# A change to a kernel

A Trainium2 kernel in raw Bass. Each change is traced through the code before it is run; then its result is given, and at the end why.

## The inputs

From the reference program:

~~~python
kernel_name = 'mk_xattn_ffn_d4_seqx_r8_e6ba6d'
~~~

The reference program's inputs, by name, type and shape:

~~~text
x: float32 [4, 256, 128]
ctx_1024: float32 [4, 512, 128]
mask_BxS2_bk0: bool [4, 512]
mask_1x1xSxS2_bk0: bool [1, 1, 256, 512]
mask_BxS2_bf1: bool [4, 512]
L0_xattn_g1: float32 [128]
L0_xattn_b1: float32 [128]
L0_xattn_g2: float32 [128]
L0_xattn_b2: float32 [128]
L0_xattn_Wq: float32 [128, 1024]
L0_xattn_Wkv: float32 [128, 2048]
L0_xattn_Wout: float32 [1024, 128]
L0_ffn_Wg: float32 [128, 8]
L0_ffn_Ws1: float32 [128, 256]
L0_ffn_Ws3: float32 [128, 256]
L0_ffn_Ws2: float32 [256, 128]
L0_ffn_We1: float32 [8, 128, 256]
L0_ffn_We3: float32 [8, 128, 256]
L0_ffn_We2: float32 [8, 256, 128]
L1_xattn_Wq: float32 [128, 128]
L1_xattn_Wk: float32 [128, 128]
L1_xattn_Wv: float32 [128, 128]
L1_xattn_Wo: float32 [128, 128]
L1_xattn_bo: float32 [128]
L1_ffn_routing_W: float32 [8, 128]
L1_ffn_expert_bias: float32 [8]
L1_ffn_sW1: float32 [128, 64]
L1_ffn_sb1: float32 [64]
L1_ffn_sW2: float32 [64, 128]
L1_ffn_sb2: float32 [128]
L1_ffn_rW1: float32 [8, 128, 64]
L1_ffn_rb1: float32 [8, 64]
L1_ffn_rW2: float32 [8, 64, 128]
L1_ffn_rb2: float32 [8, 128]
L2_xattn_Wq: float32 [128, 128]
L2_ffn_W1: float32 [8, 128, 512]
L2_ffn_b1: float32 [8, 512]
L2_ffn_W2: float32 [8, 512, 128]
L2_ffn_b2: float32 [8, 128]
L2_ffn_gate_W: float32 [128, 8]
L2_ffn_shared_W: float32 [128, 128]
L2_ffn_shared_b: float32 [128]
L2_ffn_gamma: float32 [128]
L2_ffn_beta: float32 [128]
L3_xattn_Wq: float32 [128, 128]
L3_xattn_bq: float32 [128]
L3_xattn_Wk: float32 [128, 128]
L3_xattn_bk: float32 [128]
L3_xattn_Wv: float32 [128, 128]
L3_xattn_bv: float32 [128]
L3_xattn_Wo: float32 [128, 128]
L3_xattn_bo: float32 [128]
L3_ffn_gate_w: float32 [128, 4]
L3_ffn_gate_b: float32 [4]
L3_ffn_sw1: float32 [2, 128, 512]
L3_ffn_sb1: float32 [2, 512]
L3_ffn_sw2: float32 [2, 512, 128]
L3_ffn_sb2: float32 [2, 128]
L3_ffn_rw1: float32 [4, 128, 512]
L3_ffn_rb1: float32 [4, 512]
L3_ffn_rw2: float32 [4, 512, 128]
L3_ffn_rb2: float32 [4, 128]
~~~

## The kernel

This version passes the check below. Parts that the changes do not touch are left out, as marked.

~~~python
import math
from contextlib import ExitStack
import concourse.bass as bass
from concourse import mybir
ALU = mybir.AluOpType
ACT = mybir.ActivationFunctionType
F32 = mybir.dt.float32
F32R = mybir.dt.float32r
U8 = mybir.dt.uint8
AX_X = mybir.AxisListType.X
AX_XY = mybir.AxisListType.XY
P = 128
D = 128
EPS = 1e-5
FAR = 1e30
NEVER = 3.0e38
HEADS = 16
MOE = {
# ... lines 19 to 25 left out
def build(nc, a, out):
    B, S, _ = a["x"].shape
    S2 = a["ctx_1024"].shape[1]
    NT, CT = S // P, S2 // P
    KV0 = S2 + S
    HALF = HEADS // 2
    ATT = {
# ... lines 33 to 36 left out
    with ExitStack() as ctx:
        def sb(name, shape, dt=F32):
            return ctx.enter_context(nc.sbuf_tensor(name, shape, dt))
        wq0 = sb("wq0", [P, 1024])
# ... lines 41 to 66 left out
        ident = sb("ident", [P, P])
        rowmask = sb("rowmask", [P, 2 + HEADS])
# ... lines 69 to 71 left out
        bias1 = sb("bias1", [P, NT, S2])
        bias2 = sb("bias2", [P, NT, S])
        mask1_u8 = sb("mask1_u8", [P, NT, S2], U8)
        tok = sb("tok", [P, 2, CT + NT, D])
        X = tok[:, :, CT:CT + NT, :]
        xin = sb("xin", [P, 2, NT, D])
        nrm = sb("nrm", [P, CT + NT, D])
        stats = sb("stats", [P, CT + NT, 6])
        mv = sb("mv", [P, CT + NT, 2])
        var_eps = sb("var_eps", [P, CT + NT])
        rstd = sb("rstd", [P, CT + NT])
        ctxT = sb("ctxT", [P, 2, S2])
        kvT = sb("kvT", [P, KV0])
        xnT = sb("xnT", [P, 2, S])
        mask_u8 = sb("mask_u8", [P, 2, 2, S2], U8)
        bias0 = sb("bias0", [P, KV0])
        bias3 = bias0[:, 0:S2]
        with nc.sbuf_tensor("keysT", [P, HALF, KV0], F32) as keysT, \
                nc.sbuf_tensor("qm", [P, HEADS, S], F32) as qm:
            pass
# ... lines 92 to 102 stand in the diff
        linv_wide = sb("linv_wide", [P, 2, NT, P])
        o_raw = sb("o_raw", [P, 2, S])
        oT = sb("oT", [P, HALF, S])
        hT = keysT[:, 0:4, 0:512].rearrange("p a (b c) -> p a b c", b=2)
        act_tmp = prob[:, :, 0:S]
        logit = sb("logit", [P, NT, 8])
        top8 = sb("top8", [P, NT, 8])
        cut = sb("cut", [P, NT, 8])
# ... lines 111 to 114 left out
        combT = sb("combT", [16, S])
# ... lines 116 to 121 left out
        ps = ctx.enter_context(nc.psum_tensor("ps", [P, 8, 512], F32))
# ... lines 123 to 130 left out
        names = ["bv_wide", "bv_out", "bo3", "stats", "rstd", "normed", "xT", "xnT", "x_done", "vals_zeroed", "big0_loaded", "big2_loaded", "big3_loaded", "dve_step", "pool_step", "stored", "ended"]
        for t in PHASES:
            if t[0] == "a":
                names += [t + "_" + n for n in ("proj", "ev_dve", "ev_act", "qproj", "qm", "scores", "biased", "exped",
                                                "turned", "pt_dve", "y")]
                if t != "a2":
                    names += [t + "_" + n for n in ("pt_act", "av", "o_raw", "linv", "r", "oT",
                                                    "qm_act")]
            else:
                names += [t + "_" + n for n in ("logits", "logit", "r_act", "comb", "up", "act", "down", "y_used")]
                names += ["f0_h"] if t == "f0" else [t + "_" + n for n in ("combT", "combT_sb", "b2", "r_mid")]
        names += ["f1_r_pool", "f2_sh", "f2_gl", "f2_e_stats", "f2_e_rstd"]
        s = {n: sem(n) for n in names}
        nums = sorted(x.num for x in s.values())
        assert nums == list(range(nums[0], nums[0] + len(nums)))
# ... lines 146 to 158 stand in the diff
        def before(t, r, name):
            once = {"stats": NT, "rstd": 1, "normed": NT, "xT": NT, "xnT": 1, "x_done": NT}[name]
            more = {"stats": CT + NT, "rstd": 1, "normed": CT + NT, "xT": CT, "xnT": 1}.get(name, 0)
            return once * nth(t, r) + more * min(nth(t, r), 2)
        def since(t, r, name):
            if r == 0:
                return 0
            if t == "a2":
                return {"proj": 1 + NT, "scores": NT, "biased": NT, "exped": NT, "turned": NT, "pt_dve": NT,
                        "y": NT}.get(name, 1)
            if t[0] == "a":
                nj, nch, units = len(proj_jobs(t)), HEADS // ATT[t]["hpc"], HEADS * NT
                if t != "a0" and name in ("proj", "ev_act", "ev_dve"):
                    return 8 if name == "ev_dve" else 9
# ... lines 173 to 179 stand in the diff
                    "r_act": 3 if t == "f1" else 1}.get(name, 1)
        def proj_jobs(t, r=0):
            if t == "a0":
                keys = [(hi - lo, wkv0[:, P * c:P * c + P], kvT[:, lo:hi])
                        for c in range(HALF) for lo, hi in ((0, S2), (S2, KV0))]
                return keys + [(512, kvT[:, P * k:P * k + P], wkv0[:, 1024 + 512 * j:1536 + 512 * j])
                               for k in range(KV0 // P) for j in range(2)]
            return []
        def proj_out(t, j):
            if t == "a0":
                if j < 2 * HALF:
                    lo, hi = ((0, S2), (S2, KV0))[j % 2]
# ... lines 192 to 197 stand in the diff
            return 4 + half if t == "a0" or u % 2 == 0 else 1 + 2 * half
        def expert_groups(t):
            e, n = MOE[t]["routed"], MOE[t]["shared"]
            if t == "f1":
                return [[8]] + [[i, i + 1] for i in range(0, e, 2)]
# ... lines 203 to 215 left out
        def _(sp):
            issued = {"early": 0, "rest": 0}
            def early(dst, src):
                sp.dma_start(dst, src).then_inc(w_early, 16)
                issued["early"] += 1
            def rest(dst, src):
                sp.dma_start(dst, src).then_inc(w_rest, 16)
                issued["rest"] += 1
            def col(name):
                return a[name].rearrange("(p o) -> p o", o=1)
            def load_pair(pair):
                for r in range(2):
                    one = bass.ds(2 * pair + r, 1)
                    for dst, src in (
# ... lines 230 to 234 left out
                        sp.dma_start(dst, src).then_inc(loaded, 16)
# ... lines 236 to 288 left out
            with sp.Fori(0, B // 2) as i:
                def load_big(which, dst, src):
                    sp.dma_start(dst, src).then_inc(s[which], 16)
# ... lines 292 to 298 left out
                sp.wait_ge(s["x_done"], before("f0", 1, "x_done") + NT)
# ... lines 300 to 302 left out
                sp.wait_ge(s["x_done"], before("f2", 1, "x_done") + NT)
# ... lines 304 to 307 left out
                sp.wait_ge(s["x_done"], before("a3", 1, "x_done") + NT)
                load_pair((i + 1) % (B // 2))
                for r in range(2):
                    sp.wait_ge(s["x_done"], before("f3", r, "x_done") + NT)
# ... lines 312 to 320 left out
        def _(pool):
# ... lines 322 to 332 left out
            for t in range(NT):
                nc.gpsimd.affine_select(out=bias2[:, t, :], in_=bias2[:, t, :], compare_op=ALU.is_ge, fill=-FAR,
                                        base=P * t, pattern=[[-1, S]], channel_multiplier=1).then_inc(consts_ready, 1)
# ... lines 336 to 344 left out
            with pool.Fori(0, B // 2):
                def root(mean_var, tmp, dst, signal):
# ... lines 347 to 349 left out
                    nc.gpsimd.tensor_tensor(dst, tmp, neg_half[:, 0:tmp.shape[1]], ALU.pow).then_inc(signal, 1)
                n_pool = [0]
                def ready_next(t, r):
                    n = before(t, r, "stats")
                    if t == "a0":
                        pool.wait_ge(s["stats"], n + CT + NT)
# ... lines 356 to 366 left out
                for n, (t, r) in enumerate(RUNS):
                    if (t, r) == ("f0", 0):
                        pool.wait_ge(s["x_done"], before(t, r, "x_done"))
                        nc.gpsimd.memset(vals_pad, 0.0).then_inc(s["vals_zeroed"], 1)
# ... lines 371 to 377 left out
        def _(pe):
            mm, tr = nc.tensor.matmul, nc.tensor.transpose
            pe.wait_ge(consts_ready, N_CONSTS)
            def constant_out():
                pe.wait_ge(s["bv_wide"], 1)
                pe.wait_ge(s["x_done"], before("f0", 0, "x_done"))
                for c in range(4):
                    m = mm(ps[:, 6, 0:D], vals[:, 2 + c, 0:P], wo_pad["a3"][:, c, :], start=(c == 0), stop=(c == 3))
                m.then_inc(s["bv_out"], 1)
            def turn_x(t, r):
                ready, seen = before(t, r, "normed"), before(t, r, "xnT")
                if t == "a0":
                    for k in range(CT):
                        pe.wait_ge(s["normed"], ready + k + 1)
                        tr(ps[:, 7, P * k:P * k + P], nrm[:, k, :], ident[:]).then_inc(s["xT"], 1)
                    ready += CT + NT
                    pe.wait_ge(s["xnT"], seen + 1)
                for k in range(NT):
                    pe.wait_ge(s["normed"], ready + k + 1)
                    tr(ps[:, 7, P * k:P * k + P], nrm[:, CT + k, :], ident[:]).then_inc(s["xT"], 1)
            def route(t, r):
                if t[0] == "a":
                    return
                pe.wait_ge(s["xnT"], before(t, r, "xnT") + 1)
                if t == "f0":
                    pe.wait_ge(w_rest, N_REST)
                for k in range(NT):
                    m = mm(ps[:, 7, 8 * k:8 * k + MOE[t]["routed"]], xnT[:, r, P * k:P * k + P], w_gate[t][:],
                           start=True, stop=True)
                if t == "f2":
                    for k in range(NT):
                        m = mm(ps[:, 7, S + P * k:S + P * k + P], xnT[:, r, P * k:P * k + P], w_shared2[:],
# ... lines 410 to 416 stand in the diff
                                   since(t, r, "ev_act" if k % 2 else "ev_dve") + k // 2 + 1)
                    mm(ps[:, j % 6, 0:n], lhsT, rhs, start=True, stop=True).then_inc(s[t + "_proj"], 1)
            def stacked_projections(t, r):
                for g in range(4):
                    if g == 2:
                        pe.wait_ge(s["x_done"], before(t, r, "x_done"))
                    for w, rhs in ((1, ctxT[:, r, :]), (0, xnT[:, r, :])):
                        for k in range(4):
                            m = mm(stack_out(g, w == 1)[32 * k:32 * k + 32, :], wqkv[t][:, w, 32 * g:32 * g + 32], rhs,
                                   start=True, stop=True)
                        m.then_inc(s[t + "_proj"], 1)
                pe.wait_ge(s[t + "_ev_dve"], since(t, r, "ev_dve") + 2)
# ... lines 429 to 442 stand in the diff
                if t == "a0":
                    nj = len(proj_jobs(t))
                    pe.wait_ge(s[t + "_ev_dve"], since(t, r, "ev_dve") + (nj + 1) // 2)
                    pe.wait_ge(s[t + "_ev_act"], since(t, r, "ev_act") + nj // 2)
                U = HEADS * NT
                def scores(u):
                    h, qt = unit(t, u)
                    if t == "a0":
                        pe.wait_ge(s[t + ("_qm_act" if h // 2 % 2 else "_qm")],
                                   since(t, r, "qm") + 2 * (h // 4) + h % 2 + 1)
                    else:
                        pe.wait_ge(s[t + "_ev_dve"], since(t, r, "ev_dve") + (4 if u == 1 else 2 * (h // 4) + 2))
                        pe.wait_ge(s[t + ("_qm_act" if h % 4 >= 2 else "_qm")],
                                   since(t, r, "qm") + 2 * (h // 4) + h % 2 + 1)
                    if u >= 2:
                        pe.wait_ge(s[t + "_biased"], since(t, r, "biased") + u - 1)
                    if t == "a0":
                        lhsT, kt = qm[:, h, P * qt:P * qt + P], keysT[:, h // 2, :]
                        mm(ps[:, 2 * (u % 2), 0:512], lhsT, kt[:, 0:512], start=True, stop=True)
                        m = mm(ps[:, 2 * (u % 2) + 1, 0:nk - 512], lhsT, kt[:, 512:nk], start=True, stop=True)
                    else:
                        m = mm(ps[:, 2 * (u % 2), :], qst_m[:, h, P * qt:P * qt + P], kst[:, h // 4, :],
                               start=True, stop=True)
                    m.then_inc(s[t + "_scores"], 1)
                def turn(u):
                    pe.wait_ge(s[t + "_exped"], since(t, r, "exped") + u + 1)
                    if t != "a0" and u == 0:
                        pe.wait_ge(s[t + "_ev_dve"], since(t, r, "ev_dve") + 8)
                        pe.wait_ge(s[t + "_ev_act"], since(t, r, "ev_act") + 9)
                    ago = 1 if t == "a0" else 2
                    for g in range(2):
                        if u >= ago:
                            pe.wait_ge(s[t + ("_pt_act" if g else "_pt_dve")], since(t, r, "pt_dve") + u - ago + 1)
                        for k in range(half):
                            kk = g * half + k
# ... lines 478 to 512 stand in the diff
                        route(*after)
                nch = HEADS // hpc
                wo = wo0 if t == "a0" else wo_pad[t]
                pe.wait_ge(s[t + "_oT"], since(t, r, "oT") + nch)
                for qt in range(NT):
                    for c in range(nch):
                        m = mm(ps[:, 6, P * qt:P * qt + P], oT[:, c, P * qt:P * qt + P], wo[:, c, :],
                               start=(c == 0), stop=(c == nch - 1))
                    m.then_inc(s[t + "_y"], 1)
            def attention2(r, after):
                t = "a2"
                pe.wait_ge(s["x_done"], before(t, r, "x_done"))
                mm(ps[:, 0, 0:S], wq2[:], ctxT[:, r, 0:S], start=True, stop=True).then_inc(s[t + "_proj"], 1)
                for k in range(NT):
                    mm(ps[:, 1, P * k:P * k + P], ctxT[:, r, P * k:P * k + P], wq2[:], start=True, stop=True) \
                        .then_inc(s[t + "_proj"], 1)
                mm(ps[:, 6, 0:S], wq2[:], xnT[:, r, :], start=True, stop=True).then_inc(s[t + "_qproj"], 1)
                pe.wait_ge(s[t + "_qm"], since(t, r, "qm") + 1)
                pe.wait_ge(s[t + "_ev_dve"], since(t, r, "ev_dve") + 1)
                pe.wait_ge(s[t + "_ev_act"], since(t, r, "ev_act") + 1)
                for qt in range(NT):
                    mm(ps[:, 2 + qt, 0:S], qm[:, 0, P * qt:P * qt + P], keysT[:, 0, 0:S], start=True, stop=True) \
                        .then_inc(s[t + "_scores"], 1)
                turn_x(*after)
                for qt in range(NT):
                    pe.wait_ge(s[t + "_exped"], since(t, r, "exped") + qt + 1)
                    for k in range(qt + 1):
                        m = tr(ps[:, 4 + qt, P * k:P * k + P], prob[:, qt, P * k:P * k + P], ident[:])
                    m.then_inc(s[t + "_turned"], 1)
                route(*after)
                for qt in range(NT):
                    pe.wait_ge(s[t + "_pt_dve"], since(t, r, "pt_dve") + qt + 1)
# ... lines 545 to 548 left out
            def mixture(t, r, after):
                cfg = MOE[t]
                ne, nch = cfg["routed"] + cfg["shared"], cfg["chunks"]
# ... lines 552 to 556 left out
                units = [(g, c) for g in range(len(groups)) for c in range(nch)]
# ... lines 558 to 572 left out
                def down(g):
                    pe.wait_ge(s[t + ("_h" if t == "f0" else "_act")], since(t, r, "up") + nch * (g + 1))
                    for i, e in enumerate(groups[g]):
# ... lines 576 to 578 left out
                        elif r == 1 and t == "f0":
                            pe.wait_ge(s["x_done"], before(t, r, "x_done"))
# ... lines 581 to 589 left out
                def turn_weights():
                    pe.wait_ge(s["x_done"], before(t, r, "x_done"))
# ... lines 592 to 616 left out
            with pe.Fori(0, B // 2):
                turn_x(*RUNS[0])
                for n, (t, r) in enumerate(RUNS):
                    after = RUNS[n + 1] if n + 1 < len(RUNS) else None
                    if n and RUNS[n - 1][0][0] == "f" and t[0] == "a":
                        pe.wait_ge(s["x_done"], before(t, r, "x_done"))
# ... lines 623 to 625 left out
                    if t[0] == "f":
                        mixture(t, r, after)
                        continue
                    pe.wait_ge(s["xnT"], before(t, r, "xnT") + (2 if t == "a0" else 1))
                    if t == "a2":
                        attention2(r, after)
                        continue
# ... lines 633 to 639 stand in the diff
                iteration_end(pe, "pe")
        @block.scalar
        def _(act):
            f = nc.scalar.activation
            def attention(t, r, after):
                nk, hpc = ATT[t]["nk"], ATT[t]["hpc"]
                half = nk // P // 2
                U = HEADS * NT
                def exps(u):
                    act.wait_ge(s[t + "_biased"], since(t, r, "biased") + u + 1)
                    p = prob[:, u % 4, 0:nk]
                    h, qt = unit(t, u)
# ... lines 652 to 662 stand in the diff
                    act.wait_ge(s[t + "_r"], since(t, r, "r") + c + 1)
# ... lines 664 to 674 stand in the diff
                        exps(i)
                    if after and i == 18:
                        ready_tokens(*after)
                    if after and i == (U + 4 if after[0] == "f1" else 27):
                        ready_router(*after)
            def stacked(t, g, keys):
                j = 1 if keys else 0
                dst, src = (kst if keys else qst)[:, g, :], stack_out(g, keys)
                if t == "a3":
                    ins = f(dst, src, ACT.Identity, bias=bqk3_split[:, j, g:g + 1], scale=split[:, j:j + 1])
                else:
                    ins = f(dst, src, ACT.Copy, scale=split[:, j:j + 1])
                ins.then_inc(s[t + "_ev_act"], 1)
            def stacked_queries(t, r, h):
                act.wait_ge(s[t + "_ev_dve"], since(t, r, "ev_dve") + 2 * (h // 4) + 2)
                f(qst_m[:, h, :], qst[:, h // 4, :], ACT.Copy, scale=lane8[:, h % 4:h % 4 + 1]) \
                    .then_inc(s[t + "_qm_act"], 1)
            def ready_tokens(t, r):
                n = before(t, r, "xT")
                if t == "a0":
                    act.wait_ge(w_early, N_EARLY)
                    act.wait_ge(s["xT"], n + CT + NT)
                    if r == 1:
                        act.wait_ge(s["a0_qproj"], HALF)
                    f(kvT[:, S2:KV0], ps[:, 7, 0:S], ACT.Identity, bias=gb0[:, 3:4], scale=gb0[:, 2:3]) \
# ... lines 700 to 702 left out
                nc.scalar.copy(xnT[:, r, :], ps[:, 7, 0:S]).then_inc(s["xnT"], 1)
            def ready_router(t, r):
                if t == "f0":
                    act.wait_ge(s[t + "_logit"], since(t, r, "logit") + 1)
                    f(rt[1][:], logit[:], ACT.Exp, scale=-1.0).then_inc(s[t + "_r_act"], 1)
                elif t == "f1":
# ... lines 709 to 711 left out
                    f(rt[1][:], rt[1][:], ACT.Exp, scale=-1.0).then_inc(s[t + "_r_act"], 1)
# ... lines 713 to 720 left out
            def mixture(t, r, after):
                groups, nch = expert_groups(t), MOE[t]["chunks"]
                for u in range(len(groups) * nch):
                    if after and u == 3 * nch:
                        ready_tokens(*after)
                    if after and t != "f1" and u == (5 * nch if t == "f0" else 4 * nch + nch // 2):
                        ready_router(*after)
                    e, c = groups[u // nch][0], u % nch
                    act.wait_ge(s[t + "_up"], since(t, r, "up") + u + 1)
                    h = hT[:, u % 8 // 2, u % 2, :]
                    if t == "f0":
                        if u >= 4:
                            act.wait_ge(s[t + "_h"], since(t, r, "h") + u - 3)
                        f(act_tmp[:, u % 4, :], ps[:, u % 4, 0:S], ACT.Silu).then_inc(s[t + "_act"], 1)
                        continue
                    if u >= 8:
                        act.wait_ge(s[t + "_down"], since(t, r, "down") + down_before(t, u))
                    col = e // 2 if t == "f1" else e * nch + c
                    f(h, ps[:, u % 4, 0:S], {"f1": ACT.Silu, "f2": ACT.Gelu, "f3": ACT.Relu}[t],
# ... lines 740 to 742 left out
            with act.Fori(0, B // 2):
                ready_tokens(*RUNS[0])
                for n, (t, r) in enumerate(RUNS):
                    after = RUNS[n + 1] if n + 1 < len(RUNS) else None
                    if t[0] == "f":
                        mixture(t, r, after)
                        continue
                    if t == "a2":
# ... lines 751 to 767 stand in the diff
                            act.wait_ge(s[t + "_biased"], since(t, r, "biased") + qt + 1)
                            p = prob[:, qt, 0:S]
                            f(p, p, ACT.Exp, bias=negmax[:, qt:qt + 1], scale=-1.0, accum_out=lsum[:, 0, qt:qt + 1]) \
                                .then_inc(s[t + "_exped"], 1)
                            if qt == 0:
                                ready_tokens(*after)
                        ready_router(*after)
                    else:
                        for j in range(8):
                            act.wait_ge(s[t + "_proj"], since(t, r, "proj") + j + 1)
                            stacked(t, j // 2, j % 2 == 0)
                        for h in (2, 3):
                            stacked_queries(t, r, h)
                        if t == "a1":
                            act.wait_ge(s["vals_zeroed"], 1)
                        act.wait_ge(s[t + "_proj"], since(t, r, "proj") + 9)
                        nc.scalar.copy(vals_pad[:, :, :, 0:8], ps[:, 4, :].rearrange("p (k h i) -> p k h i", k=CT, i=8)) \
                            .then_inc(s[t + "_ev_act"], 1)
                        attention(t, r, after)
                iteration_end(act, "act")
        @block.vector
        def _(dve):
# ... lines 790 to 795 left out
            def spread(src, lo, hi):
                for k in range(lo, hi):
                    ins = v.bn_stats(stats[:, k, :], src[:, k, :])
# ... lines 799 to 801 left out
            def normed(src, lo, hi, n_rstd):
                dve.wait_ge(s["rstd"], n_rstd)
                for k in range(lo, hi):
                    v.tensor_scalar(nrm[:, k, :], src[:, k, :], mv[:, k, 0:1], rstd[:, k:k + 1], ALU.subtract, ALU.mult) \
                        .then_inc(s["normed"], 1)
            def ready_spread(t, r):
                if nth(t, r) >= 2:
                    dve.wait_ge(s["x_done"], NT * (nth(t, r) - 1))
                dve.wait_ge(s["xT"], before(t, r, "xT"))
# ... lines 811 to 814 left out
            def ready_normed(t, r):
# ... lines 816 to 819 left out
                normed(tok[:, r], 0, CT + NT, n + 1)
                dve.wait_ge(s["normed"], m + CT + NT)
                spread(nrm, CT, CT + NT)
            def ready_normed_twice(t, r):
                if t == "a0":
                    normed(nrm, CT, CT + NT, before(t, r, "rstd") + 2)
            def ready_context(t, r):
                if t != "a0":
                    return
                dve.wait_ge(w_early, N_EARLY)
                dve.wait_ge(s["xT"], before(t, r, "xT") + CT)
                if r == 1:
                    dve.wait_ge(s["a0_qproj"], HALF)
                v.tensor_scalar(kvT[:, 0:S2], ps[:, 7, 0:S2], gb0[:, 0:1], gb0[:, 1:2], ALU.mult, ALU.add) \
                    .then_inc(s["xnT"], 1)
            def attention(t, r, after):
                nk, hpc, rows, scale = (ATT[t][x] for x in ("nk", "hpc", "rows", "scale"))
                half = nk // P // 2
                U = HEADS * NT
                def add_bias(u):
                    dve.wait_ge(s[t + "_scores"], since(t, r, "scores") + u + 1)
                    if u >= 4:
                        dve.wait_ge(s[t + "_turned"], since(t, r, "turned") + 2 * (u - 3))
                    b = 2 * (u % 2)
                    sc = ps[:, b:b + 2, :].rearrange("p b n -> p (b n)")[:, 0:nk]
                    bias = {"a0": bias0[:], "a1": bias1[:, unit(t, u)[1], :], "a3": bias3[:]}[t]
                    v.tensor_tensor_reduce(out=prob[:, u % 4, 0:nk], in0=sc, in1=bias, scale=-scale, scalar=NEVER,
# ... lines 847 to 857 stand in the diff
                    dve.wait_ge(s[t + "_exped"], since(t, r, "exped") + NT * hpc * (c + 1))
                    hs = slice(hpc * c, hpc * c + hpc)
                    link(v.reciprocal(linv[:, hs, :], lsum[:, hs, :]))
                    if c >= 2:
                        dve.wait_ge(s[t + "_r"], since(t, r, "r") + c - 1)
                    for qt in range(NT):
                        ins = v.tensor_copy(linv_wide[:, c % 2, qt, :].rearrange("p (h r) -> p h r", h=hpc),
                                            linv[:, hs, qt:qt + 1].broadcast_to([P, hpc, rows]))
                    ins.then_inc(s[t + "_linv"], 1)
                def scale_out(c):
                    dve.wait_ge(s[t + "_r"], since(t, r, "r") + c + 1)
# ... lines 869 to 879 stand in the diff
                        stacked_queries(t, r, 4 * (i // 8 + 1) + i % 8 // 2)
                    if after and i == 8:
                        ready_spread(*after)
                    if after and i == 11:
                        ready_normed(*after)
# ... lines 885 to 892 left out
                    if 3 <= i < U + 3:
                        copy_turned(i - 3)
                if t != "a0":
# ... lines 896 to 898 left out
                for k in range(NT):
                    v.tensor_tensor(X[:, r, k, :], X[:, r, k, :], ps[:, 6, P * k:P * k + P], ALU.add) \
                        .then_inc(s["x_done"], 1)
                if after and after[0] == "f1":
                    ready_weights(*after)
            def stacked(t, r, g, keys):
                j = 1 if keys else 0
                dst, src = (kst if keys else qst)[:, g, :], stack_out(g, keys)
                dve.wait_ge(s[t + "_ev_act"], since(t, r, "ev_act") + 2 * g + 2 - j)
# ... lines 908 to 912 left out
                ins.then_inc(s[t + "_ev_dve"], 1)
            def stacked_queries(t, r, h):
                dve.wait_ge(s[t + "_ev_dve"], since(t, r, "ev_dve") + 2 * (h // 4) + 2)
                v.tensor_scalar(qst_m[:, h, :], qst[:, h // 4, :], lane8[:, h % 4:h % 4 + 1], None, ALU.mult) \
                    .then_inc(s[t + "_qm"], 1)
            def attention2(r, after):
                t = "a2"
                ready_spread(*after)
                dve.wait_ge(s[t + "_proj"], since(t, r, "proj") + 1)
                v.tensor_copy(keysT[:, 0, 0:S], ps[:, 0, 0:S]).then_inc(s[t + "_ev_dve"], 1)
                dve.wait_ge(s[t + "_qproj"], since(t, r, "qproj") + 1)
                v.tensor_copy(qm[:, 0, :], ps[:, 6, 0:S]).then_inc(s[t + "_qm"], 1)
                ready_normed(*after)
                for qt in range(NT):
                    dve.wait_ge(s[t + "_scores"], since(t, r, "scores") + qt + 1)
                    v.tensor_tensor_reduce(out=prob[:, qt, 0:S], in0=ps[:, 2 + qt, 0:S], in1=bias2[:, qt, :],
                                           scale=-float(D ** -0.5), scalar=NEVER, op0=ALU.add, op1=ALU.min,
                                           accum_out=negmax[:, qt:qt + 1]).then_inc(s[t + "_biased"], 1)
                for qt in range(NT):
                    dve.wait_ge(s[t + "_turned"], since(t, r, "turned") + qt + 1)
                    n = P * (qt + 1)
                    v.tensor_copy(probT[:, NT * qt:NT * qt + qt + 1, :], ps[:, 4 + qt, 0:n].rearrange("p (k q) -> p k q", q=P)) \
                        .then_inc(s[t + "_pt_dve"], 1)
# ... lines 936 to 938 left out
                for qt in range(NT):
                    dve.wait_ge(s[t + "_y"], since(t, r, "y") + NT)
                    v.scalar_tensor_tensor(out=X[:, r, qt, :], in0=ps[:, 6, P * qt:P * qt + P], scalar=linv[:, 0, qt:qt + 1],
                                           in1=X[:, r, qt, :], op0=ALU.mult, op1=ALU.add).then_inc(s["x_done"], 1)
# ... lines 943 to 976 left out
            def ready_weights(t, r):
# ... lines 978 to 991 left out
                if t == "f1":
                    v.tensor_tensor(comb[:, r, :, 0:E], rt[3][:, :, 0:E], rt[0][:, :, 0:E], ALU.mult).then_inc(s[t + "_comb"], 1)
# ... lines 994 to 1016 left out
            def mixture(t, r, after):
                groups, nch = expert_groups(t), MOE[t]["chunks"]
# ... lines 1019 to 1029 left out
                def add_expert(n, e):
                    dve.wait_ge(s[t + "_down"], since(t, r, "down") + n + 1)
                    for k in range(NT):
# ... lines 1033 to 1035 left out
                        v.scalar_tensor_tensor(out=total[:, k, :], in0=ps[:, 4 + n % 2, P * k:P * k + P],
                                               scalar=comb[:, r, k, e:e + 1], in1=total[:, k, :], op0=ALU.mult,
                                               op1=ALU.add).then_inc(s["x_done" if last else t + "_y_used"], 1)
                def turned_weights():
                    dve.wait_ge(s[t + "_combT"], since(t, r, "combT") + 1)
                    v.tensor_copy(combT[0:ne, :], ps[0:ne, 6, 0:S]).then_inc(s[t + "_combT_sb"], 1)
# ... lines 1042 to 1068 left out
                for k in range(NT):
# ... lines 1070 to 1072 left out
                    else:
                        ins.then_inc(s["x_done"], 1)
                if t == "f2":
# ... lines 1076 to 1081 left out
                    for k in range(NT):
                        ins = v.tensor_scalar(acc[:, k, :], acc[:, k, :], end_mv[:, k, 0:1], end_rstd[:, k:k + 1],
                                              ALU.subtract, ALU.mult)
                    for j, op in ((1, ALU.mult), (2, ALU.add)):
# ... lines 1086 to 1089 left out
                    for k in range(NT):
                        v.tensor_tensor(X[:, r, k, :], X[:, r, k, :], acc[:, k, :], ALU.add).then_inc(s["x_done"], 1)
            with dve.Fori(0, B // 2):
# ... lines 1093 to 1100 left out
                for n, (t, r) in enumerate(RUNS):
                    after = RUNS[n + 1] if n + 1 < len(RUNS) else None
                    dve.wait_ge(s["x_done"], before(t, r, "x_done"))
                    if t == "f0":
                        dve.wait_ge(w_rest, N_REST)
                    if t[0] == "f":
                        mixture(t, r, after)
                        continue
                    if t == "a2":
                        attention2(r, after)
# ... lines 1111 to 1126 stand in the diff
                            stacked(t, r, g, False)
                            if g == 0:
                                stacked_queries(t, r, 0)
                                stacked_queries(t, r, 1)
                    attention(t, r, after)
                iteration_end(dve, "dve")
# ... lines 1133 to 1159 left out
~~~

## The check

Each version is built for the chip and then run in the instruction-level simulator with its race detector on. The run must end, and the outputs must be finite and agree with the reference within bounds. A version can fail by a data race, a semaphore race, a deadlock, NaN or inf, wrong values, a read of memory that it has not written, or a refusal by the build. The simulator fills memory that was never written with NaN and refuses most reads of bytes that still belong to an earlier tile.

## Change 1, to the kernel above

~~~diff
--- before.py
+++ after.py
@@ -92,11 +92,12 @@
         kst = sb("kst", [P, 4, S2], F32R)
         qst = sb("qst", [P, 4, S], F32R)
         qst_m = sb("qst_m", [P, HEADS, S], F32R)
-        room = sb("room", [P, HALF * KV0 + HEADS * S - 4 * S2 - 4 * S - HEADS * S])
+        probT_more = sb("probT_more", [P, HALF * KV0 - 4 * S2 - 4 * S]).ap().rearrange("p (s k q) -> p s k q", s=3, k=CT)
         vals = sb("vals", [P, 6, 1024])
         vals_pad = vals[:, 0:2, :].rearrange("p a b -> p (a b)").rearrange("p (k h r) -> p k h r", k=CT, h=HEADS)
         prob = sb("prob", [P, 4, KV0])
         probT = sb("probT", [P, 24, P])
+        probT_heads = probT[:].rearrange("p (s k t) q -> p s k (t q)", s=3, k=CT)
         negmax = sb("negmax", [P, HEADS * NT])
         lsum = sb("lsum", [P, HEADS, NT])
         linv = sb("linv", [P, HEADS, NT])
@@ -146,13 +147,27 @@
         block = ctx.enter_context(nc.Block())
         def unit(t, u):
             c, rest = divmod(u, NT * ATT[t]["hpc"])
-            qt, j = divmod(rest, ATT[t]["hpc"])
+            if t == "a0":
+                qt, j = divmod(rest, ATT[t]["hpc"])
+            else:
+                j, qt = divmod(rest, NT)
             return c * ATT[t]["hpc"] + j, qt
-        def turned_at(t, u):
-            n = ATT[t]["nk"] // P
+        def turned_at(u):
+            n = KV0 // P
             return u % (24 // n) * n
+        def turned_head(h):
+            return (probT_heads if h % 6 < 3 else probT_more)[:, h % 3]
+        def turned_to(t, u, half):
+            n = ATT[t]["nk"] // P // 2
+            if t == "a0":
+                return probT[:, turned_at(u) + half * n:turned_at(u) + half * n + n, :]
+            h, qt = unit(t, u)
+            return turned_head(h)[:, half * n:half * n + n, P * qt:P * qt + P]
         def contracted(t, u):
-            old = u - 24 // (ATT[t]["nk"] // P)
+            if t == "a0":
+                old = u - 24 // (KV0 // P)
+                return old // ATT[t]["hpc"] + 1 if old >= 0 else 0
+            old = unit(t, u)[0] - 6
             return old // ATT[t]["hpc"] + 1 if old >= 0 else 0
         def nth(t, r):
             return RUNS.index((t, r))
@@ -173,7 +188,7 @@
                 return {"proj": nj, "ev_dve": (nj + 1) // 2, "ev_act": nj // 2, "qproj": HALF,
                         "qm": HALF, "qm_act": HALF, "scores": units,
                         "biased": units, "exped": units, "turned": 2 * units, "pt_dve": units, "pt_act": units,
-                        "av": units // ATT[t]["hpc"], "y": NT}.get(name, nch)
+                        "av": HEADS * NT // 2 if t == "a0" else nch, "y": NT}.get(name, nch)
             groups = expert_groups(t)
             ne, units = first_of(groups, len(groups)), len(groups) * MOE[t]["chunks"]
             return {"up": units, "act": units, "h": units, "down": ne, "y_used": NT * (ne - (t == "f0")),
@@ -192,6 +207,13 @@
                     return keysT[:, j // 2, lo:hi], ps[:, j % 6, 0:hi - lo]
                 k, half = (j - 2 * HALF) // 2, j % 2
                 return vals[:, k, 512 * half:512 * half + 512], ps[:, j % 6, :]
+        def proj_order():
+            order = []
+            for j in range(len(proj_jobs("a0"))):
+                order.append(("kv", j))
+                if j % 3 == 2 and j // 3 < HALF:
+                    order.append(("q", j // 3))
+            return order
         def stack_out(g, keys):
             return ps[:, (0, 2, 1, 3)[g], :] if keys else ps[:, 4 + g, 0:S]
         def turned_bank(t, u, half):
@@ -410,7 +432,17 @@
                                start=True, stop=True)
                 m.then_inc(s[t + "_logits"], 1)
             def projections(t, r):
-                for j, (n, lhsT, rhs) in enumerate(proj_jobs(t, r)):
+                jobs = proj_jobs(t, r)
+                if nth(t, r):
+                    pe.wait_ge(s["x_done"], before(t, r, "x_done"))
+                for kind, j in proj_order():
+                    if kind == "q":
+                        if j >= 2:
+                            pe.wait_ge(s[t + ("_qm_act" if j % 2 else "_qm")], since(t, r, "qm") + 2 * (j // 2))
+                        mm(ps[:, 6 + j % 2, 0:S], wq0[:, P * j:P * j + P], kvT[:, S2:KV0], start=True, stop=True) \
+                            .then_inc(s[t + "_qproj"], 1)
+                        continue
+                    n, lhsT, rhs = jobs[j]
                     if j >= 6:
                         k = j - 6
                         pe.wait_ge(s[t + ("_ev_act" if k % 2 else "_ev_dve")],
@@ -429,14 +461,6 @@
                 for k in range(CT):
                     m = mm(ps[:, 4, P * k:P * k + P], ctxT[:, r, P * k:P * k + P], wqkv[t][:, 2, :], start=True, stop=True)
                 m.then_inc(s[t + "_proj"], 1)
-            def q_projection(t, r):
-                if nth(t, r):
-                    pe.wait_ge(s["x_done"], before(t, r, "x_done"))
-                for c in range(HALF):
-                    if c >= 2:
-                        pe.wait_ge(s[t + ("_qm_act" if c % 2 else "_qm")], since(t, r, "qm") + 2 * (c // 2))
-                    mm(ps[:, 6 + c % 2, 0:S], wq0[:, P * c:P * c + P], kvT[:, S2:KV0], start=True, stop=True) \
-                        .then_inc(s[t + "_qproj"], 1)
             def attention(t, r, after):
                 nk, hpc, rows = ATT[t]["nk"], ATT[t]["hpc"], ATT[t]["rows"]
                 half = nk // P // 2
@@ -478,35 +502,54 @@
                             m = tr(ps[:, turned_bank(t, u, g), P * k:P * k + P], prob[:, u % 4, P * kk:P * kk + P],
                                    ident[:])
                         m.then_inc(s[t + "_turned"], 1)
+                def spread_inverses(c):
+                    pe.wait_ge(s[t + "_linv"], since(t, r, "linv") + c + 1)
+                    for q in range(NT):
+                        m = tr(ps[:, 6, S + P * q:S + P * q + P], linv_wide[:, c % 2, q, :], ident[:])
+                    m.then_inc(s[t + "_r"], 1)
                 def av(g):
                     (c, qt), units = divmod(g, NT), range(hpc * g, hpc * g + hpc)
                     pe.wait_ge(s[t + "_pt_dve"], since(t, r, "pt_dve") + units[-1] + 1)
                     pe.wait_ge(s[t + "_pt_act"], since(t, r, "pt_act") + units[-1] + 1)
                     if g == 0:
-                        if t == "a0":
-                            pe.wait_ge(s[t + "_qm"], since(t, r, "qm") + HEADS // 2)
-                            pe.wait_ge(s[t + "_qm_act"], since(t, r, "qm_act") + HEADS // 2)
+                        pe.wait_ge(s[t + "_qm"], since(t, r, "qm") + HEADS // 2)
+                        pe.wait_ge(s[t + "_qm_act"], since(t, r, "qm_act") + HEADS // 2)
                     if qt == 0 and c >= 1:
                         pe.wait_ge(s[t + "_oT"], since(t, r, "oT") + c)
                     for k in range(nk // P):
                         for j, u in enumerate(units):
                             h = hpc * c + j
-                            val = vals[:, k, 64 * h:64 * h + 64] if t == "a0" else vals_pad[:, k, h, :]
-                            m = mm(ps[rows * j:rows * j + rows, 6, P * qt:P * qt + P], val,
-                                   probT[:, turned_at(t, u) + k, :], start=(k == 0), stop=(k == nk // P - 1))
+                            m = mm(ps[rows * j:rows * j + rows, 6, P * qt:P * qt + P], vals[:, k, 64 * h:64 * h + 64],
+                                   probT[:, turned_at(u) + k, :], start=(k == 0), stop=(k == nk // P - 1))
                     m.then_inc(s[t + "_av"], 1)
                     if qt == NT - 1:
-                        pe.wait_ge(s[t + "_linv"], since(t, r, "linv") + c + 1)
-                        for q in range(NT):
-                            m = tr(ps[:, 6, S + P * q:S + P * q + P], linv_wide[:, c % 2, q, :], ident[:])
-                        m.then_inc(s[t + "_r"], 1)
+                        spread_inverses(c)
+                def av_both(c, key_tiles):
+                    if key_tiles[0] == 0:
+                        pe.wait_ge(s[t + "_pt_dve"], since(t, r, "pt_dve") + NT * hpc * (c + 1))
+                        pe.wait_ge(s[t + "_pt_act"], since(t, r, "pt_act") + NT * hpc * (c + 1))
+                        if c >= 1:
+                            pe.wait_ge(s[t + "_oT"], since(t, r, "oT") + c)
+                    for k in key_tiles:
+                        for j in range(hpc):
+                            h = hpc * c + j
+                            m = mm(ps[rows * j:rows * j + rows, 6, 0:S], vals_pad[:, k, h, :], turned_head(h)[:, k, :],
+                                   start=(k == 0), stop=(k == CT - 1))
+                    if key_tiles[-1] == CT - 1:
+                        m.then_inc(s[t + "_av"], 1)
+                        spread_inverses(c)
                 for i in range(U + 5):
                     if i < U:
                         scores(i)
                     if 3 <= i < U + 3:
                         turn(i - 3)
-                    if i >= 5 and (i - 5) % hpc == hpc - 1:
-                        av((i - 5) // hpc)
+                    if t == "a0":
+                        if i >= 5 and (i - 5) % hpc == hpc - 1:
+                            av((i - 5) // hpc)
+                    elif i == U + 4:
+                        av_both(HEADS // hpc - 1, range(CT))
+                    elif i >= 12 and (i - 12) % 8 < 3:
+                        av_both((i - 12) // 8, ([0, 1], [2], [3])[(i - 12) % 8])
                     if after and i == 17:
                         turn_x(*after)
                     if after and i == 25:
@@ -633,7 +676,6 @@
                     if t == "a0":
                         pe.wait_ge(w_early, N_EARLY)
                         projections(t, r)
-                        q_projection(t, r)
                     else:
                         stacked_projections(t, r)
                     attention(t, r, after)
@@ -652,11 +694,10 @@
                     f(p, p, ACT.Exp, bias=negmax[:, u:u + 1], scale=-1.0, accum_out=lsum[:, h, qt:qt + 1]) \
                         .then_inc(s[t + "_exped"], 1)
                 def copy_turned(u):
-                    at = turned_at(t, u)
                     act.wait_ge(s[t + "_turned"], since(t, r, "turned") + 2 * u + 2)
                     if contracted(t, u):
                         act.wait_ge(s[t + "_av"], since(t, r, "av") + contracted(t, u))
-                    nc.scalar.copy(probT[:, at + half:at + 2 * half, :],
+                    nc.scalar.copy(turned_to(t, u, 1),
                                    ps[:, turned_bank(t, u, 1), 0:half * P].rearrange("p (k q) -> p k q", q=P)) \
                         .then_inc(s[t + "_pt_act"], 1)
                 def copy_out(c):
@@ -664,11 +705,12 @@
                     if c >= 2:
                         act.wait_ge(s[t + "_oT"], since(t, r, "oT") + c - 1)
                     nc.scalar.copy(o_raw[:, c % 2, :], ps[:, 6, 0:S]).then_inc(s[t + "_o_raw"], 1)
-                for i in range(U + 7):
+                lag = 6 if t == "a0" else 8
+                for i in range(U + lag + 1):
                     if t != "a0" and i % 8 in (1, 3) and i < 24:
                         stacked_queries(t, r, 4 * (i // 8 + 1) + 2 + i % 8 // 2)
-                    if i >= 6 and (i - 6) % (NT * hpc) == NT * hpc - 1 and (i - 6) // (NT * hpc) < HEADS // hpc:
-                        copy_out((i - 6) // (NT * hpc))
+                    if i >= lag and (i - lag) % (NT * hpc) == NT * hpc - 1:
+                        copy_out((i - lag) // (NT * hpc))
                     if 3 <= i < U + 3:
                         copy_turned(i - 3)
                     if i < U:
@@ -751,17 +793,18 @@
                         act.wait_ge(s[t + "_proj"], since(t, r, "proj") + 1 + NT)
                         nc.scalar.copy(vals[:, 2, 0:S], ps[:, 1, 0:S]).then_inc(s[t + "_ev_act"], 1)
                     elif t == "a0":
-                        nj = len(proj_jobs(t))
-                        for j in range(1, nj, 2):
-                            act.wait_ge(s[t + "_proj"], since(t, r, "proj") + j + 1)
-                            dst, src = proj_out(t, j)
-                            nc.scalar.copy(dst, src).then_inc(s[t + "_ev_act"], 1)
-                    if t == "a0":
-                        for c in range(1, HALF, 2):
-                            act.wait_ge(s[t + "_qproj"], since(t, r, "qproj") + c + 1)
-                            for j in range(2):
-                                f(qm[:, 2 * c + j, :], ps[:, 7, 0:S], ACT.Copy, scale=rowmask[:, j:j + 1]) \
-                                    .then_inc(s[t + "_qm_act"], 1)
+                        for kind, j in proj_order():
+                            if j % 2 == 0:
+                                continue
+                            if kind == "kv":
+                                act.wait_ge(s[t + "_proj"], since(t, r, "proj") + j + 1)
+                                dst, src = proj_out(t, j)
+                                nc.scalar.copy(dst, src).then_inc(s[t + "_ev_act"], 1)
+                            else:
+                                act.wait_ge(s[t + "_qproj"], since(t, r, "qproj") + j + 1)
+                                for k in range(2):
+                                    f(qm[:, 2 * j + k, :], ps[:, 7, 0:S], ACT.Copy, scale=rowmask[:, k:k + 1]) \
+                                        .then_inc(s[t + "_qm_act"], 1)
                         attention(t, r, after)
                     elif t == "a2":
                         for qt in range(NT):
@@ -847,11 +890,10 @@
                                            op0=ALU.add, op1=ALU.min, accum_out=negmax[:, u:u + 1]) \
                         .then_inc(s[t + "_biased"], 1)
                 def copy_turned(u):
-                    at = turned_at(t, u)
                     dve.wait_ge(s[t + "_turned"], since(t, r, "turned") + 2 * u + 1)
                     if contracted(t, u):
                         dve.wait_ge(s[t + "_av"], since(t, r, "av") + contracted(t, u))
-                    v.tensor_copy(probT[:, at:at + half, :],
+                    v.tensor_copy(turned_to(t, u, 0),
                                   ps[:, turned_bank(t, u, 0), 0:half * P].rearrange("p (k q) -> p k q", q=P)) \
                         .then_inc(s[t + "_pt_dve"], 1)
                 def inverse(c):
@@ -869,11 +911,12 @@
                     dve.wait_ge(s[t + "_o_raw"], since(t, r, "o_raw") + c + 1)
                     v.tensor_tensor(oT[:, c, :], o_raw[:, c % 2, :], ps[:, 6, S:2 * S], ALU.mult).then_inc(s[t + "_oT"], 1)
                 w = NT * hpc
-                for i in range(U + 8):
+                lag = 7 if t == "a0" else 9
+                for i in range(U + lag + 1):
                     if i >= 4 and (i - 4) % w == w - 1 and (i - 4) // w < HEADS // hpc:
                         inverse((i - 4) // w)
-                    if i >= 7 and (i - 7) % w == w - 1 and (i - 7) // w < HEADS // hpc:
-                        scale_out((i - 7) // w)
+                    if i >= lag and (i - lag) % w == w - 1:
+                        scale_out((i - lag) // w)
                     if i < U:
                         add_bias(i)
                     if t != "a0" and i % 8 in (1, 3) and i < 24:
@@ -1111,16 +1154,19 @@
                         continue
                     if t != "a1":
                         v.tensor_scalar(bias0[:, 0:S2], mask_u8[:, r, 0 if t == "a0" else 1, :], -1.0, FAR, ALU.add, ALU.mult)
-                    for j in range(0, len(proj_jobs(t)), 2):
-                        dve.wait_ge(s[t + "_proj"], since(t, r, "proj") + j + 1)
-                        dst, src = proj_out(t, j)
-                        v.tensor_copy(dst, src).then_inc(s[t + "_ev_dve"], 1)
                     if t == "a0":
-                        for c in range(0, HALF, 2):
-                            dve.wait_ge(s[t + "_qproj"], since(t, r, "qproj") + c + 1)
-                            for j in range(2):
-                                v.tensor_scalar(qm[:, 2 * c + j, :], ps[:, 6, 0:S], rowmask[:, j:j + 1], None, ALU.mult) \
-                                    .then_inc(s[t + "_qm"], 1)
+                        for kind, j in proj_order():
+                            if j % 2:
+                                continue
+                            if kind == "kv":
+                                dve.wait_ge(s[t + "_proj"], since(t, r, "proj") + j + 1)
+                                dst, src = proj_out(t, j)
+                                v.tensor_copy(dst, src).then_inc(s[t + "_ev_dve"], 1)
+                            else:
+                                dve.wait_ge(s[t + "_qproj"], since(t, r, "qproj") + j + 1)
+                                for k in range(2):
+                                    v.tensor_scalar(qm[:, 2 * j + k, :], ps[:, 6, 0:S], rowmask[:, k:k + 1], None, ALU.mult) \
+                                        .then_inc(s[t + "_qm"], 1)
                     else:
                         for g in range(4):
                             stacked(t, r, g, True)
~~~

### Trace

1. The hunks in order.
 - `room` becomes `probT_more`. `probT_heads` is a new view of `probT`.
 - `unit` puts heads outermost for a1/a3. `turned_head`, `turned_to` and `contracted` get new slots.
 - `since` changes "av".
 - `proj_order` is new. `projections` mixes q jobs (banks 6, 7) with kv jobs (banks 0 to 5), and `q_projection` goes.
 - PE attention gains `spread_inverses` and `av_both`.
 - ACT and DVE: new copy targets, new `lag`, a0 evictions in the new order.

2. Sizes. From `CT`=4 key tiles, `NT`=2 and `ps` offsets up to 2S=512: S=256, S2=512, KV0=768, HALF=8. `room` held 6144+4096-2048-1024-4096 = 3072 floats. `probT_more` holds 6144-2048-1024 = 3072, so there is no growth. With s=3, k=4 this gives q=256, a whole head. `probT` is 24*128 = 3072, viewed as (3,4,2)x128, and t and q are adjacent, so `(t q)` is legal.

3. Does `probT_more` alias live data? If the freed range is refilled in order, kst covers 0-2048, qst to 3072, qst_m to 7168 and `probT_more` 7168-10240. That is qm heads 4 to 15 (qm starts at 6144). qm in full is used only in a0; a2 uses `qm[:, 0, :]`, inside qst_m's range. hT reaches 3*768+512 = 2816. An a1 copy into `probT_more` waits on a `turned` increment of a PE transpose issued after every a0 matmul, and the Trainium skill's TensorE page states that matmuls complete in program order. Returning to a0, the x_done chain and `iteration_end` lie between; the body of the latter is left out. No overlap in time shows.

4. Is each slot written before it is read? For a1, u=2h+qt with hpc=4. `turned_to` writes tiles 0-1 (DVE) and 2-3 (ACT), columns 128*qt. Two units fill 4x256. `av_both(c)` waits pt_dve and pt_act at 8(c+1), so heads 4c to 4c+3 are whole.

5. Is a slot overwritten too soon? Head h shares a slot with h-6. Head 6 (u=12) waits av 1, head 10 waits (4//4)+1 = 2, head 14 waits 3. Chunk (h-6)//4 contains head h-6, and "av" rises once per chunk. `since` gives nch=4 for a1/a3 and 16 for a0, equal to the old 32/2. The counts match.

6. Can that wait lock up? Chunk 0 is contracted at PE i=12 (tiles 0,1), 13 and 14. It needs copies 0-7, made at i=10 on DVE and ACT, and linv 1, made at DVE i=11 after exps(7). Copy 12 comes at i=15, when PE has passed i=14. PE i=14 itself needs turn(11): exped 12 (ACT i=11) and pt 10 (copy 9, i=12). Chunk 1 runs at 20-22, needs oT 1 (DVE i=16), and copy 20 is at i=23. Chunk 2 runs at 28-30, needs oT 2 (DVE i=24), and copy 28 is at i=31. Chunk 3 runs at i=36 by the first branch, so the `%8<3` branch does not repeat it; it needs copy 31 (i=34) and oT 3 (i=32). Every wait listed here points at an earlier trip.

7. The lags. For a1, ACT `copy_out` falls at i=15, 23, 31, 39 in range(41); r 1 comes from PE i=14, so i=15 is reachable. DVE `scale_out` falls at 16, 24, 32, 40 in range(42). For a0, ACT runs range(39): i=9,...,37, c=0..7, and i=38 gives remainder 0. DVE runs range(40): 10,...,38. Dropping the upper guards adds no ninth chunk.

8. Bank 6. Does anything clear bits between the key tiles of `av_both`? `turn` and `scores` use other banks, `turn_x` and `route` use bank 7, and `spread_inverses` comes only after tile 3. The PSUM page gives `first_mm` clearing per bank and 32-partition quadrant; j picks its own quadrant and `start=(k == 0)` opens each once. Readers: `copy_out` waits r, `scale_out` waits o_raw, and the next chunk waits oT. No collision remains. Matmul shapes are lhsT [128,32], rhs [128,256], output 256 columns at partition 32j, all legal.

9. The new `unit` order for scores. u=0 and u=1 are both head 0; u=1 takes bank 2 and still waits ev_dve 4, the g=1 eviction. Head 4 is needed at u=8 and made at i=1; head 6 at u=12, made by ACT at i=1. `add_bias` and `exps` use `unit` alike, lsum is filled per (h,qt), and `inverse(c)` waits 8(c+1) exps. Consistent.

10. `proj_order`: 28 kv jobs, q(j//3) after j=2,5,...,23, so q7 follows kv 23 and kv 24-27 come last. All three engines walk the same list. kv j waits the eviction of j-6, q j waits 2*(j//2) mask writes, both earlier in that list, so no cycle forms. Even jobs go to DVE, odd to ACT, and the increments keep their order.

11. Suspicion: `act.wait_ge(s["a0_qproj"], HALF)` used to imply that kv was finished; now kv 24-27 follow q7 and read kvT[:, 512:768]. Can the r=1 write to kvT overtake them? ACT itself waits proj 28 for j=27 before attention. It also waits xT, whose transposes PE issues at i=17, after projections. DVE writes kvT[:, 0:512] after xT of the same transposes. Ordered by PE completion order, not by the weakened wait.

12. The removed `q_projection` carried the x_done wait; it now stands at the head of `projections`, before every bank write. DVE raises x_done for r=0 after y, which PE has already issued, so it can be met. Banks 6 and 7 before attention: the first `av` still waits all of qm and qm_act, and only a0 calls `av` now. `turn_x` at i=17 follows that, so bank 7 is free.

13. Weighing: no fault was followed to a failure. The riskiest access is the copy of head 6 over head 0's slot, closed by `contracted` with `s[t + "_av"]`; next is the kvT rewrite, closed by xT and ACT's proj wait. What stays open is left-out code that might touch the same bytes. The forecast is that the version passes.

Verdict before the run: it passes the check (chance of passing: 86 in 100).

### Result

The version deadlocked.

~~~text
DeadlockException: Deadlock detected!
simulate(): machine quiescent with 48 timeline(s) still parked — deadlock:
  core 0 I-149: parked on SemWait { wait: SyncWait { sync_type: semaphore, id: 119, ant_name: Some("x_done"), wait_mode: sem_ge_imm, wait_value: Some(24), wait_reg: None }, receive_overhead_ns: 0 }
  core 0 I-309: parked on SemWait { wait: SyncWait { sync_type: semaphore, id: 114, ant_name: Some("stats"), wait_mode: sem_ge_imm, wait_value: Some(34), wait_reg: None }, receive_overhead_ns: 35 }
  core 0 I-3222: parked on SemWait { wait: SyncWait { sync_type: semaphore, id: 192, ant_name: Some("a2_exped"), wait_mode: sem_ge_imm, wait_value: Some(1), wait_reg: None }, receive_overhead_ns: 29 }
[cut]
~~~

## Trying a fix

The third printed entry is parked on `a2_exped` >= 1. That is the wait of PE `attention2` for r=0, qt=0, since `since` returns 0 there. The x_done 24 and stats 34 entries belong to other timelines, likely downstream; the rest is cut. Only the ACT branch with `ACT.Exp` on `prob[:, qt, 0:S]` raises `a2_exped`. Formerly ACT had two chains: a2's `vals` copy or a0's evictions, then a new `if t == "a0":` followed by `elif t == "a2":`. The change deleted that second `if` and moved the mask writes and `attention` under the first chain's `elif t == "a0":`. So a2 takes the first branch, and its second branch, with the exps, `ready_tokens` and `ready_router`, is unreachable. A repair must run both a2 parts in order; here a0 opens a new chain. DVE and PE leave a2 by `continue`, so they lack the slip.

~~~diff
--- before.py
+++ after.py
@@ -793,5 +793,5 @@
                         act.wait_ge(s[t + "_proj"], since(t, r, "proj") + 1 + NT)
                         nc.scalar.copy(vals[:, 2, 0:S], ps[:, 1, 0:S]).then_inc(s[t + "_ev_act"], 1)
-                    elif t == "a0":
+                    if t == "a0":
                         for kind, j in proj_order():
                             if j % 2 == 0:
~~~

With a0 opening its own chain, a2 copies `vals`, raises `a2_ev_act`, and then reaches both exps and the preparation of the next run. a0, a1 and a3 keep their branches, and no count or tile changes. The remaining risk is a fault that the stop in a2 hid, in a3 or in the return to a0. Since a3 uses the schedule that a1 already completed, and `probT_more` is ordered by PE, a pass is likely. Chance of passing: 92 in 100.

The patched version passed the check.

The pass confirms that one restored `if` is enough: a2 again runs its `vals` copy and then its exps, and no second fault shows in the check, though the patched version was not run on a chip. The patch cures the fault without adding a wait or giving up any part of the change. The reading that the `x_done` and `stats` waits lie downstream rests partly on left-out lines.

## Why change 1 failed

The rule is the code's own: in one `if`/`elif` chain the first true branch excludes the rest, so a repeated test emits nothing. A chip would hang too, since the wait has no producer; the Trainium skill's page on debugging hangs names unsatisfiable semaphore waits as a cause.

The trace in hindsight. No step visited the a2 path on ACT. Step 1 reduced the hunk to "ACT and DVE: new copy targets, new `lag`, a0 evictions in the new order", which hides that two `if` chains became one. Step 10 then checked only the a0 order, and the a2 branch was assumed to keep its reach.

The hunk shows the removed `if t == "a0":` and, as context, both the a2 copy above `elif t == "a0":` and the later `elif t == "a2":`. Taking t="a2" through it ends at the `vals[:, 2, 0:S]` copy, while PE's wait for `a2_exped` is printed in `attention2`.

Step 13's claim that what stays open is left-out code was therefore false: the fault stood in printed lines. The slot, lag and "av" figures of steps 4, 5 and 7 hold, and the patched version passes with them unchanged.

To carry over. When a diff merges or reorders `if`/`elif` chains that emit instructions, take every value of the tested name through the new chain, and check that each semaphore waited on elsewhere still has an emitted increment.
